# A change to a kernel

A Trainium2 kernel in raw Bass. Each change is traced through the code before it is run; then its result is given, and at the end why.

## The inputs

From the reference program:

~~~python
kernel_name = 'mk_prb_d1_jaxref_r8_01c802'
~~~

The reference program's inputs, by name, type and shape:

~~~text
L0_attn_x: float32 [32, 256, 128]
L0_attn_wq: float32 [128, 1024]
L0_attn_wk: float32 [128, 256]
L0_attn_wv: float32 [128, 256]
L0_attn_wr: float32 [128, 64]
L0_attn_wo: float32 [1024, 128]
L0_ffn_Win: float32 [128, 64]
L0_ffn_bin_: float32 [64]
L0_ffn_W1: float32 [64, 16]
L0_ffn_b1: float32 [64, 16]
L0_ffn_W2: float32 [64, 16]
L0_ffn_b2: float32 [64]
L0_ffn_Wout: float32 [64, 128]
L0_ffn_bout: float32 [128]
~~~

## The kernel

This version passes the check below. Parts that the changes do not touch are left out, as marked.

~~~python
import concourse.bass as bass
from concourse import mybir
from contextlib import ExitStack
import numpy as np
B, N, E = 32, 256, 128
NH, NKV, D, ND = 16, 4, 64, 4
# ... lines 7 to 12 stand in the diff
EPS = 1.0e-5
ROUND = 12582912.0
TURN = 6.283185
C_ID, C_TRI, C_BEFORE, C_FREQ, C_COLS = 0, 128, 256, 384, 385
# ... lines 17 to 25 left out
def routed_attention_block(nc, x, wq, wk, wv, wr, wo, Win, bin_, W1, b1, W2, b2, Wout, bout, consts, out):
# ... lines 27 to 29 left out
    with ctx:
        def sb(name, shape, dt=fp32):
            return ctx.enter_context(nc.sbuf_tensor(name, shape, dt))
        def sem(name):
            return ctx.enter_context(nc.semaphore(name))
        cst = sb("cst", [128, C_COLS])
        ident = cst[:, C_ID:C_ID + 128]
        ident_bf = sb("ident_bf", [128, 128], bf16)
# ... lines 38 to 41 left out
        quarter = sb("quarter", [128, 1])
# ... lines 43 to 49 left out
        wo_sb = sb("wo_sb", [128, HP, E])
        win_sb = sb("win_sb", [128, M])
        wout_sb = sb("wout_sb", [128, NB, E])
        bin_sb = sb("bin_sb", [128, 1])
        b2_sb = sb("b2_sb", [128, 1])
        w1_sb = sb("w1_sb", [128, INNER])
        b1_sb = sb("b1_sb", [128, INNER])
# ... lines 57 to 77 left out
        smax = sb("smax", [128, NB * NH, 1])
        ssum = sb("ssum", [128, NB * NH, 1])
        wslot = sb("wslot", [128, 2, NB, NH, 2])
        pos_bf = sb("pos_bf", [128, NB * NH, 2], bf16)
# ... lines 82 to 88 stand in the diff
        neg_s = sb("neg_s", [128, 2, 3, 512])
        neg_max = sb("neg_max", [128, 2, 4])
        expd = sb("expd", [128, 2, 3, 512])
        total = sb("total", [128, 2, 4])
        recip = sb("recip", [128, 2, 4])
        coef = sb("coef", [128, 2, 4])
        sums = sb("sums", [128, 2, 768])
# ... lines 96 to 103 stand in the diff
        res = sb("res", [128, 2, NB, E])
        wk_in = prod[:, 0, 0, 0:NKV * D]
        st = expd[:, 0, 0, 0:B * NB * 6].rearrange("p (t c) -> p t c", c=6)
        def pb(name):
            return ctx.enter_context(nc.psum_tensor(name, [128, 512], fp32))
        p_score = [pb(f"p_score{u}") for u in range(3)]
        p_q, p_k, p_misc, p_pt, p_y = (pb(n) for n in ("p_q", "p_k", "p_misc", "p_pt", "p_y"))
        consts_in, weights_in = sem("consts_in"), sem("weights_in")
        x_all_in, norm_step, std_ready = sem("x_all_in"), sem("norm_step"), sem("std_ready")
        norm_sync, weights_made, consts_made = sem("norm_sync"), sem("weights_made"), sem("consts_made")
        zeroed, stats_read = sem("zeroed"), sem("stats_read")
        x_ln_in = [sem("x_ln_in0"), sem("x_ln_in1")]
        x_res_in = [sem("x_res_in0"), sem("x_res_in1")]
        stored = [sem("stored0"), sem("stored1")]
        xn_made, xnT_mm, xnT_made = sem("xn_made"), sem("xnT_mm"), sem("xnT_made")
        logits_mm, logits_made, sT_made = sem("logits_mm"), sem("logits_made"), sem("sT_made")
        route_step, mem_made, slot_made, slot_exp = sem("route_step"), sem("mem_made"), sem("slot_made"), sem("slot_exp")
        diff_made, wslot_made = sem("diff_made"), sem("wslot_made")
        pos_mm, pos_sel, pos_made = sem("pos_mm"), sem("pos_sel"), sem("pos_made")
        code_mm, code_made = sem("code_mm"), sem("code_made")
        v_mm, v_made = sem("v_mm"), sem("v_made")
        turn_mm, turn_made, whole_made = sem("turn_mm"), sem("turn_made"), sem("whole_made")
        frac_made, abs_made, table_made = sem("frac_made"), sem("abs_made"), sem("table_made")
# ... lines 127 to 132 stand in the diff
        relu_made, g_step = sem("relu_made"), sem("g_step")
        pe_waited, dve_waited = sem("pe_waited"), sem("dve_waited")
        out_mm, out_read, out_made = sem("out_mm"), sem("out_read"), sem("out_made")
        WEIGHT_LOADS = 7 + 6 * NB
        x_tok = x.rearrange("b (n p) e -> p b n e", p=128)
        out_tok = out.rearrange("b (n p) e -> p b n e", p=128)
# ... lines 139 to 145 stand in the diff
            return b * 8 + (16 - 8 * par)
        def body(eng, steps, prologue):
            prologue()
            steps(0, 0, True)
            with eng.Fori(0, (B - 2) // 2) as i:
# ... lines 151 to 160 left out
        def _(sp):
            def load_ln(nb, par):
                wait(sp, xn_made, nb - 1)
                sp.dma_start(x_ln[:, par], x_tok[:, bass.ds(nb, 1)]).then_inc(x_ln_in[par], 16)
            def place(b, hp, par):
                H, r = b * HP + hp, hp % 2
                wait(sp, rot_made, 2 * H + 2)
                wait(sp, score_mm, 6 * H - 6)
                if hp == 0:
                    sp.wait_ge(code_made, 2 * b + 2)
                for h in range(2):
                    sp.dma_start(qk[64 * h:64 * h + 64, r, :, h, :], rot[64 * h:64 * h + 64, r]).then_inc(qk_in[r], 16)
# ... lines 173 to 181 stand in the diff
                sp.dma_start(wk_in, wk).then_inc(weights_in, 16)
                sp.dma_start(wv_sb[:, :], wv).then_inc(weights_in, 16)
                sp.dma_start(wr_sb[:, :], wr).then_inc(weights_in, 16)
                sp.dma_start(wo_sb[:, :, :], wo.rearrange("(h p) e -> p h e", p=128)).then_inc(weights_in, 16)
                sp.dma_start(win_sb[:, :], Win).then_inc(weights_in, 16)
                sp.dma_start(bout_sb[:, :], bout.rearrange("(o e) -> o e", o=1).broadcast_to([128, E])).then_inc(weights_in, 16)
                col = lambda v: v.rearrange("(m o) -> m o", o=1)
                for blk in range(NB):
                    rows = slice(64 * blk, 64 * blk + 64)
                    for dst, src in ((w1_sb, W1), (b1_sb, b1), (w2_sb, W2)):
                        sp.dma_start(dst[rows, :], src).then_inc(weights_in, 16)
                    sp.dma_start(bin_sb[rows, :], col(bin_)).then_inc(weights_in, 16)
                    sp.dma_start(b2_sb[rows, :], col(b2)).then_inc(weights_in, 16)
                load_ln(0, 0)
                sp.dma_start(x_res[:, 0], x_tok[:, 0:1]).then_inc(x_res_in[0], 16)
# ... lines 197 to 208 stand in the diff
                        if more:
# ... lines 210 to 219 stand in the diff
            sp.wait_ge(stored[0], 16 * (B // 2))
            sp.wait_ge(stored[1], 16 * (B // 2))
        @block.tensor
        def _(pe):
# ... lines 224 to 230 stand in the diff
            def logits(nb, par):
                pe.wait_ge(xnT_made, nb + 1)
                for blk in range(NB):
                    mm(p_misc[:, 64 * blk:64 * blk + 64], xnT[:, par, 128 * blk:128 * blk + 128], wr_sb[:, :],
                       start=True, stop=True)
                for blk in range(NB):
                    last = mm(p_misc[64 * blk:64 * blk + 64, 128:256], win_sb[:, :],
                              xnT[:, par, 128 * blk:128 * blk + 128], start=True, stop=True)
                last.then_inc(logits_mm, 1)
# ... lines 240 to 246 stand in the diff
                last.then_inc(v_mm, 1)
            def positions(nb, par):
                pe.wait_ge(mem_made, nb + 1)
                pe.wait_ge(v_made, nb + 1)
                m = mem_bf[:, :, :].rearrange("p (n h) d -> p n (h d)", n=NB)
                mm(p_misc[:, 0:64], before_bf[:, :], m[:, 0], start=True, stop=True)
                mm(p_misc[:, 64:128], ones_bf[:, :], m[:, 0], start=True, stop=False)
                mm(p_misc[:, 64:128], before_bf[:, :], m[:, 1], start=False, stop=True).then_inc(pos_mm, 1)
            def codes(nb, par):
                pe.wait_ge(slot_made, nb + 1)
                pe.wait_ge(pos_sel, nb + 1)
                pe.sem_inc(pe_waited, 1)
                for s in range(2):
                    for blk in range(NB):
# ... lines 261 to 277 stand in the diff
                pe.wait_ge(xnT_made, b + 1)
                wait(pe, q_prod, H)
                mm(p_q[:, 0:256], wq_sb[:, 128 * hp:128 * hp + 128], xnT[:, par], start=True, stop=True)
                mm(p_q[:, 256:512], wq_rot[:, 128 * hp:128 * hp + 128], xnT[:, par], start=True, stop=True).then_inc(q_mm, 1)
                if hp % 2 == 0:
                    wait(pe, k_prod, H)
# ... lines 284 to 287 left out
            def scores(b, g):
# ... lines 289 to 293 left out
                wait(pe, score_neg, 3 * G - 2)
                for s in range(2):
                    last = mm(p_score[0][:, 256 * s:256 * s + 256], q[:, 256 * s:256 * s + 128], key[:, :, 0:128],
                              start=True, stop=True)
                last.then_inc(score_mm, 1)
                for s in range(2):
                    wait(pe, score_neg, 3 * G - 1 + s)
                    mm(p_score[1 + s][:, :], q[:, 256 * s + 128:256 * s + 256], key, start=True, stop=True).then_inc(score_mm, 1)
            def transpose_probs(b, g):
                G = b * NH + g
                pe.wait_ge(probs_made, G + 1)
                wait(pe, pt_made, G)
                for j in range(3):
                    last = nc.tensor.transpose(p_pt[:, 128 * j:128 * j + 128], probs[:, g % 2, 128 * j:128 * j + 128], ident)
                last.then_inc(pt_mm, 1)
            def mix_values(b, g, par):
                G, h, kv = b * NH + g, g % 2, g // (NH // NKV)
                pe.wait_ge(pt_made, G + 1)
                pe.wait_ge(v_made, b + 1)
                if h == 0:
                    wait(pe, yT_made, b * HP + g // 2)
# ... lines 315 to 331 stand in the diff
                pe.wait_ge(weights_in, 16 * WEIGHT_LOADS)
                pe.wait_ge(weights_made, 5)
                transpose_x(0, 0)
                logits(0, 0)
# ... lines 336 to 349 stand in the diff
                    if there:
                        transpose_probs(lb, g)
                    lb, g, there = lagged(b, k, 4)
                    if there:
                        mix_values(lb, g, par if k >= 4 else 1 - par)
                    if k < NH and k % 2 == 1:
                        hp = (k + 3) // 2
                        if hp < HP:
                            project(b, hp, par)
                        elif more:
                            project(b + 1, hp - HP, 1 - par)
                    if more and k == 0:
# ... lines 362 to 378 stand in the diff
            def keep_xT(nb, par):
# ... lines 380 to 391 stand in the diff
                fn(v_sb[:, par].rearrange("p n d -> p (n d)"), p_misc[:, :], ACT.Copy).then_inc(v_made, 1)
            def slot_exps(nb):
                act.wait_ge(diff_made, nb + 1)
                wait(act, wslot_made, nb)
                fn(se[:, :, :], sv[:, :, :], ACT.Exp).then_inc(slot_exp, 1)
            def keep_codes(nb, par):
                act.wait_ge(code_mm, nb + 1)
                for r in range(2):
# ... lines 400 to 420 stand in the diff
                wait(act, slots_added, 2 * G - 3)
                wait(act, probs_made, G - 1)
                for s in range(2):
                    last = fn(expd[:, r, 0, 256 * s:256 * s + 256], neg_s[:, r, 0, 256 * s:256 * s + 256], ACT.Exp,
                              bias=neg_max[:, r, s:s + 1], scale=-1.0, accum_out=total[:, r, s:s + 1])
                last.then_inc(exp_made, 1)
                wait(act, slots_added, 2 * G - 2)
                for s in range(2):
                    act.wait_ge(score_neg, 3 * G + 2 + s)
                    fn(expd[:, r, 1 + s, :], neg_s[:, r, 1 + s, :], ACT.Exp, bias=neg_max[:, r, 2 + s:3 + s], scale=-1.0,
                       accum_out=total[:, r, 2 + s:3 + s]).then_inc(exp_made, 1)
            def keep_probsT(b, g):
                G = b * NH + g
# ... lines 434 to 460 stand in the diff
                    lb, g, there = lagged(b, k, 3)
                    if there:
# ... lines 463 to 487 stand in the diff
            tt, ts, stt = nc.vector.tensor_tensor, nc.vector.tensor_scalar, nc.vector.scalar_tensor_tensor
            lgv = lg[:, :, :]
            def norm(nb, par):
                dve.wait_ge(x_ln_in[par], loads_of(nb, par))
                wait(dve, xnT_mm, nb)
                for blk in range(NB):
                    t = nb * NB + blk
                    last = ts(xn[:, blk, :], x_ln[:, par, blk, :], mean[:, bass.ds(t, 1)], rstd[:, bass.ds(t, 1)],
                              ALU.subtract, ALU.mult)
# ... lines 497 to 503 stand in the diff
                    dve.wait_ge(route_step, nb * STEPS + count[0])
                if part == 0:
                    dve.wait_ge(logits_made, nb + 1)
                    wait(dve, pos_mm, nb)
                    wait(dve, code_mm, nb)
                    l = lambda a, b_: lgv[:, :, a:b_]
                    tt(ge0[:, :, :], l(0, 1).broadcast_to([128, NB * NH, 3]), l(1, 4), ALU.is_ge)
# ... lines 511 to 513 left out
                    tt(win[:, :, 1:2], ge1[:, :, 0:1], ge1[:, :, 1:2], ALU.add)
                    step(tt(win[:, :, 2:4], ge0[:, :, 1:3], ge1[:, :, :], ALU.add))
                    tt(win[:, :, 0:1], win[:, :, 0:1], ge0[:, :, 2:3], ALU.add)
                    tt(win[:, :, 1:2], win[:, :, 1:2], ge0[:, :, 0:1], ALU.subtract)
                    tt(win[:, :, 2:3], win[:, :, 2:3], ge2[:, :, :], ALU.subtract)
                    step(tt(win[:, :, 3:4], win[:, :, 3:4], ge2[:, :, :], ALU.add))
                    for n, (op, bound) in enumerate(((ALU.is_ge, 2.0), (ALU.is_ge, 1.0), (ALU.is_le, 0.0), (ALU.is_le, 1.0))):
# ... lines 521 to 526 stand in the diff
                    step(tt(slot[:, 0, :, 2:3], mem[:, :, 2:3], low[:, :, :], ALU.is_gt))
                    step(tt(slot[:, 1], mem[:, :, :], slot[:, 0], ALU.subtract))
                    ins = tt(sel[:, :, 0, :], slot[:, 0], lgv, ALU.mult)
                    ins.then_inc(slot_made, 1)
                    step(tt(sel[:, :, 1, :], slot[:, 1], lgv, ALU.mult))
                    step(nc.vector.tensor_reduce(sv[:, :, :], sel[:, :, :, :], AX.X, ALU.add))
                    step(tt(smax[:, :, :], sv[:, :, 0:1], sv[:, :, 1:2], ALU.max))
                    assert count[0] == 10
                    tt(sv[:, :, :], sv[:, :, :], smax[:, :, :].broadcast_to([128, NB * NH, 2]), ALU.subtract).then_inc(diff_made, 1)
                else:
# ... lines 537 to 540 left out
                    tt(w, se[:, :, :], ssum[:, :, :].broadcast_to([128, NB * NH, 2]), ALU.mult).then_inc(wslot_made, 1)
                    dve.wait_ge(pos_mm, nb + 1)
                    pos = p_misc[:, 0:128].rearrange("p (a d) -> p a d", d=ND)
                    tt(sel[:, :, 0, :], pos, slot[:, 0], ALU.mult)
                    tt(sel[:, :, 1, :], pos, slot[:, 1], ALU.mult).then_inc(pos_sel, 1)
# ... lines 546 to 562 stand in the diff
                    wait(dve, rot_made, 2 * H - 1 + what)
                    for c in range(2):
                        last = tt(prod[:, what, c].rearrange("p (s i) -> p s i", s=2),
                                  bank[:, 256 * c:256 * c + 256].rearrange("p (o i) -> p o i", o=1).broadcast_to([128, 2, N]),
                                  table[:, c], ALU.mult)
                    last.then_inc(prod_done, 1)
            def negate(b, g):
# ... lines 570 to 572 left out
                wait(dve, exp_made, 3 * G - 5)
                dve.sem_inc(dve_waited, 1)
                for s in range(2):
                    cols = slice(256 * s, 256 * s + 256)
                    last = ttr(out=neg_s[:, r, 0, cols], in0=p_score[0][:, cols], in1=causal0[:, :, :].rearrange("p t j -> p (t j)"),
                               scale=-SCALE, scalar=3.0e38, op0=ALU.add, op1=ALU.min, accum_out=neg_max[:, r, s:s + 1])
                last.then_inc(score_neg, 1)
                for s in range(2):
                    dve.wait_ge(score_mm, 3 * G + 2 + s)
                    wait(dve, exp_made, 3 * G - 4 + s)
                    dve.sem_inc(dve_waited, 1)
                    ttr(out=neg_s[:, r, 1 + s, :], in0=p_score[1 + s][:, :], in1=causal1[:, :, :].rearrange("p t j -> p (t j)"),
                        scale=-SCALE, scalar=3.0e38, op0=ALU.add, op1=ALU.min,
                        accum_out=neg_max[:, r, 2 + s:3 + s]).then_inc(score_neg, 1)
            def combine(b, g, par):
# ... lines 588 to 591 left out
                tt(coef[:, r].rearrange("p (n s) -> p n s", n=NB), wslot[:, par, :, g, :],
                   recip[:, r].rearrange("p (n s) -> p n s", n=NB), ALU.mult).then_inc(coef_step, 1)
                dve.wait_ge(coef_step, 4 * G + 2)
                dve.wait_ge(slots_added, 2 * G + 2)
                wait(dve, pt_mm, G - 1)
                p0, p1 = probs[:, r, 0:128], probs[:, r, 128:384]
                ts(p0, sums[:, r, 0:128], coef[:, r, 0:1], None, ALU.mult).then_inc(coef_step, 1)
                ts(p1, sums[:, r, 256:512], coef[:, r, 2:3], None, ALU.mult).then_inc(coef_step, 1)
                dve.wait_ge(coef_step, 4 * G + 3)
# ... lines 601 to 617 stand in the diff
                for blk in range(NB):
                    last = tt(res[:, par, blk, :], part[:, blk, :], bout_sb[:, :], ALU.add)
                last.then_inc(out_made, 1)
            def prologue():
                dve.wait_ge(consts_in, 16)
                for dst, src in ((ident_bf, ident), (before_bf, cst[:, C_BEFORE:C_BEFORE + 128])):
                    nc.vector.tensor_copy(dst[:, :], src).then_inc(consts_made, 1)
                nc.vector.memset(ones_bf[:, :], 1.0).then_inc(consts_made, 1)
                nc.vector.memset(quarter[:, :], float(np.pi / 2))
                nc.vector.memset(eps[:, :], EPS)
                nc.vector.memset(causal1[:, :, 0:128], 0.0)
                nc.vector.memset(slot[:, :, :, :], 0.0)
                tri = cst[:, C_TRI:C_TRI + 128]
                for t in range(2):
# ... lines 632 to 638 stand in the diff
                        nc.vector.bn_stats(st[:, bass.ds(tile, 1), :].rearrange("p a b -> p (a b)"),
                                           stage[:, bass.ds(tile * 128, 128)]).then_inc(stats_read, 1)
                dve.wait_ge(stats_read, B * NB)
# ... lines 642 to 653 left out
                ts(vb[:, :], va[:, :], 1.0 / E, None, ALU.mult).then_inc(norm_sync, 1)
# ... lines 655 to 658 left out
                step(tt(vb[:, :], rstd[:, :], rstd[:, :], ALU.mult))
                step(tt(vb[:, :], vb[:, :], va[:, :], ALU.mult))
                step(ts(vb[:, :], vb[:, :], -0.5, 1.5, ALU.mult, ALU.add))
                step(tt(rstd[:, :], rstd[:, :], vb[:, :], ALU.mult))
# ... lines 663 to 676 stand in the diff
                        negate(b, k)
# ... lines 678 to 715 stand in the diff
                for what, prod_done in enumerate((q_prod, k_prod)):
                    pool.wait_ge(prod_done, H + 1)
                    tt(rot[:, r, what], prod[:, what, 0], prod[:, what, 1], ALU.add).then_inc(rot_made, 1)
            def add_slots(b, g):
                G, r = b * NH + g, g % 2
                pool.wait_ge(exp_made, 3 * G + 1)
                wait(pool, probs_made, G - 1)
                e = expd[:, r, 0].rearrange("p (s t j) -> p s t j", s=2, t=2)
                tt(sums[:, r, 0:256].rearrange("p (s j) -> p s j", s=2), e[:, :, 0], e[:, :, 1], ALU.add).then_inc(slots_added, 1)
                pool.wait_ge(exp_made, 3 * G + 3)
                tt(sums[:, r, 256:768].rearrange("p (s j) -> p s j", s=2), expd[:, r, 1:3, 0:256], expd[:, r, 1:3, 256:512],
                   ALU.add).then_inc(slots_added, 1)
            def prologue():
                nc.gpsimd.memset(wout_sb[:, :, :], 0.0).then_inc(zeroed, 1)
                nc.gpsimd.memset(qk[:, :, :, :, :], 0.0).then_inc(zeroed, 1)
                pool.wait_ge(weights_in, 16 * WEIGHT_LOADS)
                halves = lambda t: t.rearrange("p (h c f) -> p h c f", c=2, f=F)
                q_from, q_to = halves(wq_sb[:, :]), halves(wq_rot[:, :])
                nc.gpsimd.tensor_scalar(q_to[:, :, 0], q_from[:, :, 1], -1.0, None, ALU.mult).then_inc(weights_made, 1)
                nc.gpsimd.tensor_copy(q_to[:, :, 1], q_from[:, :, 0]).then_inc(weights_made, 1)
                k_from = halves(wk_in)
                both = lambda v: v.rearrange("p h (o f) -> p h o f", o=1).broadcast_to([128, NKV, 2, v.shape[-1]])
# ... lines 738 to 745 stand in the diff
                    lb, g, there = lagged(b, k, 1)
                    if there:
                        add_slots(lb, g)
                    if k < NH and k % 2 == 0:
                        hp = (k + 2) // 2
                        if hp < HP:
# ... lines 752 to 760 stand in the diff
def kernel(**inputs):
    import numpy as _np
    import concourse.bacc as _bacc
# ... lines 764 to 777 left out
~~~

## The check

Each version is built for the chip and then run in the instruction-level simulator with its race detector on. The run must end, and the outputs must be finite and agree with the reference within bounds. A version can fail by a data race, a semaphore race, a deadlock, NaN or inf, wrong values, a read of memory that it has not written, or a refusal by the build. The simulator fills memory that was never written with NaN and refuses most reads of bytes that still belong to an earlier tile.

## Change 1, to the kernel above

~~~diff
--- before.py
+++ after.py
@@ -7,6 +7,8 @@
 HP = NH // 2
 NB = N // 128
 F = D // 2
+GH = 128 // F
+NG = NH // GH
 M, INNER = 64, 16
 SCALE = float(D) ** -0.5
 BIG = 1.0e9
@@ -82,7 +84,8 @@
         code = sb("code", [64, 2, 2, 2 * N])
         turns = sb("turns", [128, 2, 2 * N])
         whole = sb("whole", [128, 2, 2 * N])
-        cs = sb("cs", [128, 2, HP, 2, 2 * N])
+        cs = sb("cs", [128, 2, NG, 2, 2 * N])
+        pair_cs = sb("pair_cs", [128, 2, 2, 2 * N])
         prod = sb("prod", [128, 2, 2, 2 * N])
         rot = sb("rot", [128, 2, 2, 2 * N])
         qk = sb("qk", [128, 2, 2, 2, 2 * N])
@@ -96,8 +99,8 @@
         probs = sb("probs", [128, 2, 384])
         probsT = sb("probsT", [128, 2, 384])
         v_sb = sb("v_sb", [128, 2, NB, NKV * D])
-        yT = sb("yT", [128, HP, N])
-        sT = sb("sT", [128, 128])
+        yT = sb("yT", [128, 2, HP, N])
+        sT = sb("sT", [128, 2, 128])
         hT = sb("hT", [128, 4, 128])
         gT = sb("gT", [128, 2, 128])
         part = sb("part", [128, NB, E])
@@ -127,6 +130,7 @@
         q_mm, k_mm, q_prod, k_prod = sem("q_mm"), sem("k_mm"), sem("q_prod"), sem("k_prod")
         rot_made = sem("rot_made")
         qk_in = [sem("qk_in0"), sem("qk_in1")]
+        pair_cs_in = [sem("pair_cs_in0"), sem("pair_cs_in1")]
         score_mm, score_neg, exp_made, slots_added = sem("score_mm"), sem("score_neg"), sem("exp_made"), sem("slots_added")
         coef_step, probs_made, pt_mm, pt_made = sem("coef_step"), sem("probs_made"), sem("pt_mm"), sem("pt_made")
         y_mm, yT_made = sem("y_mm"), sem("yT_made")
@@ -139,7 +143,6 @@
         def wait(eng, s, value):
             if not (isinstance(value, int) and value <= 0):
                 eng.wait_ge(s, value)
-        TURNS = {7: (0,), 8: (1, 2), 9: (3, 4), 10: (5, 6), 11: (7,)}
         def first(b):
             return isinstance(b, int) and b == 0
         def loads_of(b, par):
@@ -173,9 +176,19 @@
                     head = 2 * hp + h
                     c0 = 64 - 64 * h
                     sp.dma_start(qk[c0:c0 + ND, r, :, h, :], code[ND * head:ND * head + ND, par]).then_inc(qk_in[r], 16)
+            def replicate(b, hp, par):
+                H, r = b * HP + hp, hp % 2
+                sp.wait_ge(table_made, 4 * b + (2 if hp < GH // 2 else 4))
+                wait(sp, q_prod, H - 1)
+                wait(sp, k_prod, H - 1)
+                for h in range(2):
+                    rows = cs[64 * (hp % 2) + F * h:64 * (hp % 2) + F * h + F, par, hp // 2]
+                    for half in range(2):
+                        to = 64 * h + F * half
+                        sp.dma_start(pair_cs[to:to + F, r], rows).then_inc(pair_cs_in[r], 16)
             def prologue():
                 sp.dma_start(cst[:, :], consts).then_inc(consts_in, 16)
-                stage = cs[:, 1].rearrange("p a b c -> p (a b c)").rearrange("p (t n e) -> p t n e", t=B, n=NB)
+                stage = cs[:, :, :, :, :].rearrange("p q a b c -> p (q a b c)").rearrange("p (t n e) -> p t n e", t=B, n=NB)
                 for q in range(4):
                     sp.dma_start(stage[:, 8 * q:8 * q + 8], x_tok[:, 8 * q:8 * q + 8]).then_inc(x_all_in, 16)
                 sp.dma_start(wq_sb[:, :], wq).then_inc(weights_in, 16)
@@ -197,12 +210,24 @@
                 sp.wait_ge(zeroed, 2)
                 for blk in range(NB):
                     sp.dma_start(wout_sb[64 * blk:64 * blk + 64, blk, :], Wout).then_inc(weights_in, 16)
+                replicate(0, 0, 0)
+                replicate(0, 1, 0)
                 place(0, 0, 0)
             def steps(b, par, more):
                 for k in range(NH):
                     if k == 0 and more:
                         load_ln(b + 1, 1 - par)
-                    if k == 7:
+                    if k % 2 == 0 and k < NH - 2:
+                        place(b, k // 2 + 1, par)
+                    if k == NH - 2 and more:
+                        place(b + 1, 0, 1 - par)
+                    if k % 2 == 0:
+                        hp = k // 2 + 2
+                        if hp < HP:
+                            replicate(b, hp, par)
+                        elif more:
+                            replicate(b + 1, hp - HP, 1 - par)
+                    if k == NH - 1:
                         if not first(b):
                             sp.wait_ge(out_made, b)
                             sp.dma_start(out_tok[:, bass.ds(b - 1, 1)], res[:, 1 - par]).then_inc(stored[1 - par], 16)
@@ -210,10 +235,6 @@
                             if not first(b):
                                 sp.wait_ge(stored[1 - par], loads_of(b - 1, 1 - par))
                             sp.dma_start(x_res[:, 1 - par], x_tok[:, bass.ds(b + 1, 1)]).then_inc(x_res_in[1 - par], 16)
-                    if k % 2 == 0 and k < NH - 2:
-                        place(b, k // 2 + 1, par)
-                    if k == NH - 2 and more:
-                        place(b + 1, 0, 1 - par)
             body(sp, steps, prologue)
             sp.wait_ge(out_made, B)
             sp.dma_start(out_tok[:, B - 1:B], res[:, (B - 1) % 2]).then_inc(stored[(B - 1) % 2], 16)
@@ -224,7 +245,7 @@
             mm = nc.tensor.matmul
             def transpose_x(nb, par):
                 pe.wait_ge(xn_made, nb + 1)
-                wait(pe, turn_made, HP * nb)
+                wait(pe, out_read, nb - 2)
                 for blk in range(NB):
                     last = nc.tensor.transpose(p_misc[:, 128 * blk:128 * blk + 128], xn[:, blk, :], ident)
                 last.then_inc(xnT_mm, 1)
@@ -240,7 +261,6 @@
             def values(nb, par):
                 pe.wait_ge(logits_made, nb + 1)
                 pe.wait_ge(sT_made, nb + 1)
-                wait(pe, out_read, nb - 1)
                 for blk in range(NB):
                     last = mm(p_misc[:, 256 * blk:256 * blk + 256], xnT[:, par, 128 * blk:128 * blk + 128],
                               wv_sb[:, :], start=True, stop=True)
@@ -261,17 +281,17 @@
                         at = 256 * s + 128 * blk
                         last = nc.tensor.transpose(p_misc[0:64, at:at + 128], slot[:, s, NH * blk:NH * blk + NH, :].rearrange("p h d -> p (h d)"), ident)
                 last.then_inc(code_mm, 1)
-            def turn(nb, hp):
-                if hp == 0:
+            def turn(nb, t):
+                if t == 0:
                     pe.wait_ge(pos_made, nb + 1)
                     pe.wait_ge(code_made, 2 * nb + 2)
-                wait(pe, turn_made, HP * nb + hp)
+                wait(pe, turn_made, NG * nb + t)
                 for s in range(2):
                     for blk in range(NB):
                         at = 256 * s + 128 * blk
-                        for h in range(2):
-                            one = pos_bf[:, NH * blk + 2 * hp + h, s:s + 1].broadcast_to([128, D])
-                            last = mm(p_misc[64 * h:64 * h + 64, at:at + 128], one, ident_bf[:, :], start=True, stop=True)
+                        for h in range(GH):
+                            one = pos_bf[:, NH * blk + GH * t + h, s:s + 1].broadcast_to([128, F])
+                            last = mm(p_misc[F * h:F * h + F, at:at + 128], one, ident_bf[:, :], start=True, stop=True)
                 last.then_inc(turn_mm, 1)
             def project(b, hp, par):
                 H = b * HP + hp
@@ -315,17 +335,13 @@
                 rows, vs = slice(64 * h, 64 * h + 64), slice(D * kv, D * kv + D)
                 mm(p_y[rows, 0:256], v_sb[:, par, 0, vs], probsT[:, g % 2, 0:256], start=True, stop=False)
                 mm(p_y[rows, 128:256], v_sb[:, par, 1, vs], probsT[:, g % 2, 256:384], start=False, stop=True).then_inc(y_mm, 1)
-            def project_out(b, par, *bank_read):
-                for s, value in bank_read:
-                    pe.wait_ge(s, value)
+            def project_out(b, par, blk):
                 pe.wait_ge(yT_made, HP * b + HP)
                 pe.wait_ge(g_step, INNER * (b + 1))
-                for blk in range(NB):
-                    o = p_misc[:, 128 * blk:128 * blk + 128]
-                    for hp in range(HP):
-                        mm(o, yT[:, hp, 128 * blk:128 * blk + 128], wo_sb[:, hp, :], start=(hp == 0), stop=False)
-                    last = mm(o, gT[:, par, :], wout_sb[:, blk, :], start=False, stop=True)
-                last.then_inc(out_mm, 1)
+                o = p_misc[:, 128 * blk:128 * blk + 128]
+                for hp in range(HP):
+                    mm(o, yT[:, par, hp, 128 * blk:128 * blk + 128], wo_sb[:, hp, :], start=(hp == 0), stop=False)
+                mm(o, gT[:, par, :], wout_sb[:, blk, :], start=False, stop=True).then_inc(out_mm, 1)
             def prologue():
                 pe.wait_ge(consts_in, 16)
                 pe.wait_ge(consts_made, 3)
@@ -336,14 +352,12 @@
                 values(0, 0)
                 positions(0, 0)
                 codes(0, 0)
-                for hp in range(HP):
-                    turn(0, hp)
+                for t in range(NG):
+                    turn(0, t)
                 project(0, 0, 0)
                 project(0, 1, 0)
             def steps(b, par, more):
                 for k in range(NH + (0 if more else 4)):
-                    if more and 7 <= k < 11:
-                        turn(b + 1, 2 * (k - 7))
                     if k < NH:
                         scores(b, k)
                     lb, g, there = lagged(b, k, 3)
@@ -362,17 +376,26 @@
                         transpose_x(b + 1, 1 - par)
                     if more and k == 1:
                         logits(b + 1, 1 - par)
-                    if k == 4 and not first(b):
-                        project_out(b - 1, 1 - par, *(((logits_made, b + 2), (sT_made, b + 2)) if more else ((turn_made, HP * B),)))
+                    if more and k == 2:
+                        values(b + 1, 1 - par)
+                    if more and k == 3:
+                        positions(b + 1, 1 - par)
                     if more and k == 5:
-                        values(b + 1, 1 - par)
-                        positions(b + 1, 1 - par)
-                    if more and k == 6:
                         codes(b + 1, 1 - par)
-                    if more and 7 <= k < 11:
-                        turn(b + 1, 2 * (k - 7) + 1)
+                    if more and 6 <= k < 6 + NG:
+                        turn(b + 1, k - 6)
+                    if k == 11 and not first(b):
+                        if more:
+                            pe.wait_ge(turn_made, NG * (b + 2))
+                        else:
+                            pe.wait_ge(out_read, b - 1)
+                        project_out(b - 1, 1 - par, 0)
+                    if k == 12 and not first(b):
+                        project_out(b - 1, 1 - par, 1)
             body(pe, steps, prologue)
-            project_out(B - 1, (B - 1) % 2, (out_read, B - 1))
+            pe.wait_ge(out_read, B - 1)
+            for blk in range(NB):
+                project_out(B - 1, (B - 1) % 2, blk)
         @block.scalar
         def _(act):
             fn = nc.scalar.activation
@@ -380,12 +403,12 @@
                 act.wait_ge(xnT_mm, nb + 1)
                 wait(act, q_mm, HP * (nb - 1))
                 fn(xnT[:, par], p_misc[:, 0:256], ACT.Copy).then_inc(xnT_made, 1)
-            def keep_logits(nb):
+            def keep_logits(nb, par):
                 act.wait_ge(logits_mm, nb + 1)
                 wait(act, wslot_made, nb)
-                wait(act, relu_made, INNER * nb)
+                wait(act, relu_made, INNER * (nb - 1))
                 fn(lg[:, :, :].rearrange("p a d -> p (a d)"), p_misc[:, 0:128], ACT.Copy).then_inc(logits_made, 1)
-                fn(sT[:, :], p_misc[:, 128:256], ACT.Identity, bias=bin_sb[:, 0:1]).then_inc(sT_made, 1)
+                fn(sT[:, par], p_misc[:, 128:256], ACT.Identity, bias=bin_sb[:, 0:1]).then_inc(sT_made, 1)
             def keep_values(nb, par):
                 act.wait_ge(v_mm, nb + 1)
                 wait(act, y_mm, NH * (nb - 1))
@@ -400,21 +423,22 @@
                     wait(act, qk_in[r], 64 * (HP // 2) * (nb - 1))
                 fn(code[:, par, 0, :], p_misc[0:64, :], ACT.Copy, scale=-1.0, bias=1.0).then_inc(code_made, 1)
                 fn(code[:, par, 1, :], p_misc[0:64, :], ACT.Copy, scale=-BIG).then_inc(code_made, 1)
-            def keep_turns(nb, hp):
-                act.wait_ge(turn_mm, HP * nb + hp + 1)
-                wait(act, frac_made, HP * nb + hp - 1)
-                fn(turns[:, hp % 2], p_misc[:, :], ACT.Copy, scale=cst[:, C_FREQ:C_FREQ + 1]).then_inc(turn_made, 1)
+            def keep_turns(nb, t):
+                act.wait_ge(turn_mm, NG * nb + t + 1)
+                wait(act, frac_made, NG * nb + t - 1)
+                fn(turns[:, t % 2], p_misc[:, :], ACT.Copy, scale=cst[:, C_FREQ:C_FREQ + 1]).then_inc(turn_made, 1)
             def trig(nb, par):
-                act.wait_ge(abs_made, HP * (nb + 1))
-                act.wait_ge(frac_made, HP * (nb + 1))
-                cos, sin = cs[:, par, :, 0, :], cs[:, par, :, 1, :]
-                fn(cos, cos, ACT.Sin, bias=quarter[:, 0:1], scale=-TURN).then_inc(table_made, 1)
-                fn(sin, sin, ACT.Sin, scale=TURN).then_inc(table_made, 1)
-            def relus(nb, js):
+                for groups in (slice(0, 1), slice(1, NG)):
+                    if groups.start == 0:
+                        act.wait_ge(abs_made, NG * (nb + 1))
+                    cos, sin = cs[:, par, groups, 0, :], cs[:, par, groups, 1, :]
+                    fn(cos, cos, ACT.Sin, bias=quarter[:, 0:1], scale=-TURN).then_inc(table_made, 1)
+                    fn(sin, sin, ACT.Sin, scale=TURN).then_inc(table_made, 1)
+            def relus(b, par, js):
                 for j in js:
-                    act.wait_ge(sT_made, nb + 1)
-                    wait(act, g_step, INNER * nb + j - 3)
-                    fn(hT[:, j % 4], sT[:, :], ACT.Relu, bias=b1_sb[:, j:j + 1], scale=w1_sb[:, j:j + 1]).then_inc(relu_made, 1)
+                    act.wait_ge(sT_made, b + 1)
+                    wait(act, g_step, INNER * b + j - 3)
+                    fn(hT[:, j % 4], sT[:, par], ACT.Relu, bias=b1_sb[:, j:j + 1], scale=w1_sb[:, j:j + 1]).then_inc(relu_made, 1)
             def exps(b, g):
                 G, r = b * NH + g, g % 2
                 act.wait_ge(score_neg, 3 * G + 1)
@@ -434,27 +458,28 @@
                 act.wait_ge(pt_mm, G + 1)
                 wait(act, y_mm, G - 1)
                 fn(probsT[:, g % 2], p_pt[:, 0:384], ACT.Copy).then_inc(pt_made, 1)
-            def keep_yT(b, hp):
+            def keep_yT(b, hp, par):
                 act.wait_ge(y_mm, 2 * (b * HP + hp) + 2)
                 if hp == 0:
-                    wait(act, out_mm, b)
-                fn(yT[:, hp], p_y[:, 0:256], ACT.Copy).then_inc(yT_made, 1)
+                    wait(act, out_mm, NB * (b - 1))
+                fn(yT[:, par, hp], p_y[:, 0:256], ACT.Copy).then_inc(yT_made, 1)
             def prologue():
                 act.wait_ge(norm_sync, 1)
                 fn(vc[:, :], vb[:, :], ACT.Sqrt, bias=eps[:, 0:1]).then_inc(std_ready, 1)
                 keep_xT(0, 0)
-                keep_logits(0)
+                keep_logits(0, 0)
                 keep_values(0, 0)
                 slot_exps(0)
                 keep_codes(0, 0)
-                for hp in range(HP):
-                    keep_turns(0, hp)
+                for t in range(NG):
+                    keep_turns(0, t)
                 trig(0, 0)
-                relus(0, range(INNER))
             def steps(b, par, more):
                 for k in range(NH + (0 if more else 4)):
-                    if more and 7 <= k < 11:
-                        keep_turns(b + 1, 2 * (k - 7))
+                    if more and k == 4:
+                        slot_exps(b + 1)
+                    if more and k == 12:
+                        trig(b + 1, 1 - par)
                     lb, g, there = lagged(b, k, 1)
                     if there:
                         exps(lb, g)
@@ -463,25 +488,21 @@
                         keep_probsT(lb, g)
                     lb, g, there = lagged(b, k, 4)
                     if there and g % 2 == 1:
-                        keep_yT(lb, g // 2)
+                        keep_yT(lb, g // 2, par if k >= 4 else 1 - par)
+                    if 2 <= k < 2 + INNER // 2:
+                        relus(b, par, range(2 * (k - 2), 2 * (k - 2) + 2))
                     if not more:
                         continue
                     if k == 0:
                         keep_xT(b + 1, 1 - par)
                     if k == 1:
-                        keep_logits(b + 1)
+                        keep_logits(b + 1, 1 - par)
+                    if k == 2:
+                        keep_values(b + 1, 1 - par)
                     if k == 5:
-                        keep_values(b + 1, 1 - par)
-                        slot_exps(b + 1)
-                    if k == 6:
                         keep_codes(b + 1, 1 - par)
-                    if 7 <= k < 11:
-                        keep_turns(b + 1, 2 * (k - 7) + 1)
-                    if k == 12:
-                        trig(b + 1, 1 - par)
-                    if k in (2, 3, 4, 8):
-                        j = (2, 3, 4, 8).index(k)
-                        relus(b + 1, range(4 * j, 4 * j + 4))
+                    if 6 <= k < 6 + NG:
+                        keep_turns(b + 1, k - 6)
             body(act, steps, prologue)
         @block.vector
         def _(dve):
@@ -497,7 +518,7 @@
                 last.then_inc(xn_made, 1)
             def route(nb, par, part):
                 STEPS = 12
-                count = [0 if part == 0 else 10]
+                count = [(0, 4, 10)[part]]
                 def step(ins):
                     count[0] += 1
                     ins.then_inc(route_step, 1)
@@ -521,6 +542,7 @@
                         last = ts(mem[:, :, n:n + 1], win[:, :, n:n + 1], bound, None, op)
                     step(last)
                     nc.vector.tensor_copy(mem_bf[:, :, :], mem[:, :, :]).then_inc(mem_made, 1)
+                elif part == 1:
                     nc.vector.tensor_copy(slot[:, 0, :, 0:1], mem[:, :, 0:1])
                     tt(slot[:, 0, :, 1:2], mem[:, :, 1:2], mem[:, :, 0:1], ALU.is_gt)
                     step(tt(low[:, :, :], mem[:, :, 0:1], mem[:, :, 1:2], ALU.add))
@@ -546,17 +568,17 @@
                     dve.wait_ge(pos_sel, nb + 1)
                     with nc.allow_low_precision(reason="positions are integers below 256, exact in bf16"):
                         nc.vector.tensor_reduce(pos_bf[:, :, :], sel[:, :, :, :], AX.X, ALU.add).then_inc(pos_made, 1)
-            def rounds(nb, hp):
-                dve.wait_ge(turn_made, HP * nb + hp + 1)
-                wait(dve, frac_made, HP * nb + hp - 1)
-                ts(whole[:, hp % 2], turns[:, hp % 2], ROUND, -ROUND, ALU.add, ALU.add).then_inc(whole_made, 1)
-            def absolutes(nb, par, hp):
-                dve.wait_ge(frac_made, HP * nb + hp + 1)
-                stt(cs[:, par, hp, 0, :], cs[:, par, hp, 1, :], -1.0, cs[:, par, hp, 1, :], ALU.mult, ALU.max).then_inc(abs_made, 1)
-            def rotate(b, hp, par):
+            def rounds(nb, t):
+                dve.wait_ge(turn_made, NG * nb + t + 1)
+                wait(dve, frac_made, NG * nb + t - 1)
+                ts(whole[:, t % 2], turns[:, t % 2], ROUND, -ROUND, ALU.add, ALU.add).then_inc(whole_made, 1)
+            def absolutes(nb, par, t):
+                dve.wait_ge(frac_made, NG * nb + t + 1)
+                stt(cs[:, par, t, 0, :], cs[:, par, t, 1, :], -1.0, cs[:, par, t, 1, :], ALU.mult, ALU.max).then_inc(abs_made, 1)
+            def rotate(b, hp):
                 H = b * HP + hp
-                dve.wait_ge(table_made, 2 * b + 2)
-                table = cs[:, par, hp].rearrange("p c (s i) -> p c s i", s=2)
+                dve.wait_ge(pair_cs_in[hp % 2], 64 * (b * (HP // 2) + hp // 2 + 1))
+                table = pair_cs[:, hp % 2].rearrange("p c (s i) -> p c s i", s=2)
                 for what, (bank, mm_done, n, prod_done) in enumerate(((p_q, q_mm, H + 1, q_prod),
                                                                       (p_k, k_mm, b * (HP // 2) + hp // 2 + 1, k_prod))):
                     dve.wait_ge(mm_done, n)
@@ -601,17 +623,17 @@
                 stt(p0, sums[:, r, 128:256], coef[:, r, 1:2], p0, ALU.mult, ALU.add)
                 dve.wait_ge(coef_step, 4 * G + 4)
                 stt(p1, sums[:, r, 512:768], coef[:, r, 3:4], p1, ALU.mult, ALU.add).then_inc(probs_made, 1)
-            def gate(nb, par, js):
+            def gate(b, par, js):
                 for j in js:
-                    dve.wait_ge(relu_made, INNER * nb + j + 1)
+                    dve.wait_ge(relu_made, INNER * b + j + 1)
                     if j == 0:
-                        wait(dve, out_mm, nb - 1)
+                        wait(dve, out_mm, NB * (b - 1))
                         ts(gT[:, par], hT[:, 0], w2_sb[:, 0:1], b2_sb[:, 0:1], ALU.mult, ALU.add).then_inc(g_step, 1)
                     else:
-                        dve.wait_ge(g_step, INNER * nb + j)
+                        dve.wait_ge(g_step, INNER * b + j)
                         stt(gT[:, par], hT[:, j % 4], w2_sb[:, j:j + 1], gT[:, par], ALU.mult, ALU.add).then_inc(g_step, 1)
             def finish(b, par):
-                dve.wait_ge(out_mm, b + 1)
+                dve.wait_ge(out_mm, NB * (b + 1))
                 dve.wait_ge(x_res_in[par], loads_of(b, par))
                 tt(part[:, :, :], p_misc[:, 0:256].rearrange("p (n e) -> p n e", n=NB), x_res[:, par], ALU.add).then_inc(out_read, 1)
                 dve.wait_ge(out_read, b + 1)
@@ -632,7 +654,7 @@
                     nc.vector.tensor_copy(causal0[:, t], tri)
                     nc.vector.tensor_copy(causal1[:, t, 128:256], tri)
                 dve.wait_ge(x_all_in, 64)
-                stage = cs[:, 1].rearrange("p a b c -> p (a b c)")
+                stage = cs[:, :, :, :, :].rearrange("p q a b c -> p (q a b c)")
                 with dve.Fori(0, B * NB // 8) as i:
                     for t in range(8):
                         tile = i * 8 + t
@@ -663,14 +685,14 @@
                 norm(0, 0)
                 route(0, 0, 0)
                 route(0, 0, 1)
-                for hp in range(HP):
-                    rounds(0, hp)
-                    if hp >= 1:
-                        absolutes(0, 0, hp - 1)
-                absolutes(0, 0, HP - 1)
-                rotate(0, 0, 0)
+                route(0, 0, 2)
+                for t in range(NG):
+                    rounds(0, t)
+                    if t >= 1:
+                        absolutes(0, 0, t - 1)
+                absolutes(0, 0, NG - 1)
+                rotate(0, 0)
                 dve.wait_ge(weights_in, 16 * WEIGHT_LOADS)
-                gate(0, 0, range(INNER))
             def steps(b, par, more):
                 for k in range(NH + (0 if more else 2)):
                     if k < NH:
@@ -678,38 +700,35 @@
                     if k < NH and k % 2 == 0:
                         hp = (k + 2) // 2
                         if hp < HP:
-                            rotate(b, hp, par)
+                            rotate(b, hp)
                         elif more:
-                            rotate(b + 1, 0, 1 - par)
+                            rotate(b + 1, 0)
                     lb, g, there = lagged(b, k, 2)
                     if there:
                         combine(lb, g, par if k >= 2 else 1 - par)
-                    if k == 5 and not first(b):
+                    if 3 <= k < 3 + INNER // 2:
+                        gate(b, par, range(2 * (k - 3), 2 * (k - 3) + 2))
+                    if k == 13 and not first(b):
                         finish(b - 1, 1 - par)
                     if not more:
                         continue
                     if k == 0:
                         norm(b + 1, 1 - par)
-                    if k == 1:
-                        route(b + 1, 1 - par, 0)
-                    if k == 6:
-                        route(b + 1, 1 - par, 1)
-                    for hp in TURNS.get(k - 1, ()):
-                        absolutes(b + 1, 1 - par, hp)
-                    for hp in TURNS.get(k, ()):
-                        rounds(b + 1, hp)
-                    if k in (3, 4, 5, 9):
-                        j = (3, 4, 5, 9).index(k)
-                        gate(b + 1, 1 - par, range(4 * j, 4 * j + 4))
+                    if 2 <= k < 5:
+                        route(b + 1, 1 - par, k - 2)
+                    if 8 <= k < 8 + NG:
+                        absolutes(b + 1, 1 - par, k - 8)
+                    if 7 <= k < 7 + NG:
+                        rounds(b + 1, k - 7)
             body(dve, steps, prologue)
             finish(B - 1, (B - 1) % 2)
         @block.gpsimd
         def _(pool):
             tt = nc.gpsimd.tensor_tensor
-            def part_turns(nb, par, hp):
-                pool.wait_ge(whole_made, HP * nb + hp + 1)
+            def part_turns(nb, par, t):
+                pool.wait_ge(whole_made, NG * nb + t + 1)
                 wait(pool, k_prod, HP * (nb - 1))
-                tt(cs[:, par, hp, 1, :], turns[:, hp % 2], whole[:, hp % 2], ALU.subtract).then_inc(frac_made, 1)
+                tt(cs[:, par, t, 1, :], turns[:, t % 2], whole[:, t % 2], ALU.subtract).then_inc(frac_made, 1)
             def add_rotated(b, hp):
                 H, r = b * HP + hp, hp % 2
                 wait(pool, qk_in[r], 64 * (b * (HP // 2) + hp // 2))
@@ -738,8 +757,8 @@
                 nc.gpsimd.tensor_copy(wk_two[:, :, :, :], both(wk_in.rearrange("p (h d) -> p h d", h=NKV))).then_inc(weights_made, 1)
                 nc.gpsimd.tensor_scalar(wk_rot[:, :, :, 0:F], both(k_from[:, :, 1]), -1.0, None, ALU.mult).then_inc(weights_made, 1)
                 nc.gpsimd.tensor_copy(wk_rot[:, :, :, F:D], both(k_from[:, :, 0])).then_inc(weights_made, 1)
-                for hp in range(HP):
-                    part_turns(0, 0, hp)
+                for t in range(NG):
+                    part_turns(0, 0, t)
                 add_rotated(0, 0)
             def steps(b, par, more):
                 for k in range(NH + (0 if more else 1)):
@@ -752,9 +771,8 @@
                             add_rotated(b, hp)
                         elif more:
                             add_rotated(b + 1, 0)
-                    if more:
-                        for hp in TURNS.get(k, ()):
-                            part_turns(b + 1, 1 - par, hp)
+                    if more and 7 <= k < 7 + NG:
+                        part_turns(b + 1, 1 - par, k - 7)
             body(pool, steps, prologue)
 _INS = ["L0_attn_x", "L0_attn_wq", "L0_attn_wk", "L0_attn_wv", "L0_attn_wr", "L0_attn_wo", "L0_ffn_Win", "L0_ffn_bin_",
         "L0_ffn_W1", "L0_ffn_b1", "L0_ffn_W2", "L0_ffn_b2", "L0_ffn_Wout", "L0_ffn_bout"]
~~~

### Trace

1. The diff, in order:
- `GH = 4`, `NG = 4` are added.
- `cs` shrinks to [128,2,4,2,512]; `pair_cs` [128,2,2,512] and `pair_cs_in` are new; `yT` and `sT` gain a parity.
- `TURNS` goes.
- SP: `replicate` is added, `stage` spans all of `cs`, and the store moves to k = 15.
- PE: `transpose_x` waits on `out_read`, `values` loses a wait, `turn` writes four 32-row blocks, `project_out` splits by `blk`, and the p_misc schedule moves.
- ACT: `keep_logits`, `keep_turns`, `trig`, `relus`, `keep_yT` change; relus run for the current b.
- DVE: route has three parts; `rounds`, `absolutes`, `rotate`, `gate`, `finish` change.
- Pool: `part_turns` counts by NG.

2. Space and stage. `cs` falls from 64 KiB to 32 KiB per partition; `pair_cs` takes 8 KiB, `yT` 8 KiB more, `sT` 512 B more: the net falls. `stage` needs 32*2*128 = 8192 floats and `cs` holds 2*4*2*512 = 8192: an exact fit. It now covers parity 0, which `part_turns(0,0,t)` writes in the prologue. That waits on `whole_made`, raised by `rounds` after the DVE passed `stats_read`. Closed.

3. Does `pair_cs` hold the right rows? Group t = hp//2, head 2hp+h = 4t + 2(hp%2) + h, row 32 times the last two terms = `64*(hp%2)+F*h`. Each goes to both halves of 64h. `turn` puts head GH*t+h at F*h. The frequency constants are left out; the weights are rotated by halves of F, which fits a period of 32 rows, so no fault is shown. All bytes of a slot are written by four DMAs, 64 counts.

4. Turn's operands. `p_misc[F*h:F*h+F]` starts at 0, 32, 64, 96 with 32 output rows. The Trainium skill's TensorE page allows column tiles at those starts. Each matmul has start and stop, so clearing bits over bank and quadrant loses no partial sum. Legal.

5. Order on `pair_cs`. Write: `replicate` H waits `q_prod` and `k_prod` >= H-1, so rotations through H-2, the last reader of slot r, are over. Read: `rotate` waits 64*(4b+hp//2+1): 64 for H=0 and H=1 on their own semaphores, 128 for H=2, 256 for b=0, hp=6. Can another DMA fill the count early? The next replicate on that slot is issued only after the rotation that consumed the full count, so no. The DMA page's warning about two transfers sharing a semaphore is met because all four are waited for together.

6. Order on `cs`. `table_made` rises four per batch: 4b+2 for group 0 (hp 0, 1), 4b+4 for the rest. `trig` waits for all `abs_made`; each absolute waited for its frac, so dropping the `frac_made` wait loses nothing. Rewriting `cs[par]` in `part_turns` waits `k_prod` HP*(nb-1); those rotations followed the arrival of their replicas, so the DMA reads are over. Closed.

7. SP deadlock? Step b, k=12: `place(b,7)`, then `replicate(b+1,0)` waiting for `table_made` 4(b+1)+2. ACT gives that at its k=12 head, needing absolutes t=3 at the DVE's k=11 end, whose `negate(b,11)` needs exps(9), ACT k=10. The DVE needs the replica at k=14 in `rotate(b+1,0)`; `rotate(b,7)` at k=12 uses one issued at SP k=10. SP k=14 then places H of b+1, hp 0. SP k=15 waits `out_made` b, from `finish(b-1)` at DVE k=13 after PE k=12. No cycle.

8. p_misc in step b: transpose k=0, logits 1, values 2, positions 3, codes 5, turns 6–9, project_out 11 and 12, finish 13. `values` waits `logits_made` and `sT_made`; `positions` waits `v_made`; `codes` waits `pos_sel`; `turn` waits `code_made` and then `turn_made`. `project_out` waits `turn_made` NG*(b+2). Both blocks' groups run without other p_misc matmuls between them, and block 0 is complete before block 1 clears bits.

9. Does `transpose_x` race with the last `keep_turns`? In step 1 `out_read` >= 0 is free, and step 0 had no `project_out`. But `xn_made` 3 comes from `norm(2)`, after the DVE's `rounds(1,3)`, which waited `turn_made` 8. Ordered. For later steps `out_read` b-1 means `finish(b-2)` has read. In step 31, `out_read` 30 covers `finish(29)`; the tail waits for 31. Closed.

10. `keep_values(b+1)` at ACT k=2 waits `y_mm` NH*b, which includes head 15 of b-1, mixed at PE k=3. Does PE block first? At k=3 the mix precedes `positions`, which is what waits for `v_made`; the mix needs `keep_probsT(15)`, which ACT does at k=2 before `keep_values`. PE's `values` at k=2 needs only ACT k=1. No cycle.

11. Route. Part 1 has six visible steps (low, slot, slot difference, sel, reduce, smax); `assert count[0] == 10` with start 4 agrees. Part 1 at DVE k=3 gives `diff_made`; ACT's `slot_exps` heads k=4; part 2 at DVE k=4 uses it; codes at PE k=5 needs `pos_sel`. DVE k=3 needs relus of ACT k=2, which precede `keep_values`. `pos_bf` is rewritten after the DVE saw all earlier turns read through `turn_made`.

12. Gate and relu. At ACT k the later j = 2k-3 needs 2k-6 gate steps, done at DVE k-1. `sT[1-par]` is rewritten at k=1, after relus of b-1 on the same engine and by `relu_made` INNER*b. `gT[par]` waits `out_mm` NB*(b-1), as does `yT[par]` at hp 0: projections through b-2, both blocks. `project_out(b-1)` reads 1-par and waits `yT_made` HP*b and `g_step` INNER*b. `finish(c)` waits NB*(c+1). Counts agree.

13. x_res and res. The load of x_res for b+1 follows `out_made` b, so `finish(b-1)` has read the slot, and follows `stored` for that parity, so res is free when a later finish sees `x_res_in`. Turn buffers keep depth two: `keep_turns` t=2 waits frac of t=0, Pool k=7, before ACT k=8's need.

14. The forecast is a pass. The riskiest access is the replicated table's slot reuse, closed by `wait(sp, q_prod, H - 1)` and `wait(sp, k_prod, H - 1)`; second is `transpose_x` in step 1, closed through `xn_made`. What remains is the unseen frequency column and the builder's view of a tile at row 96.

Verdict before the run: it passes the check (chance of passing: 83 in 100).

### Result

The version passed the check.

## Why change 1 passed

A near version deadlocked:

~~~text
DeadlockException: Deadlock detected!
simulate(): machine quiescent with 17 timeline(s) still parked — deadlock:
  Core 0: DVE waits for PE, PE waits for DVE.
  The program has branches, so an instruction said to be still to come may never run.
  Core 0: DVE is stuck at I-6051 (TensorScalarPtr, kernel.py:632): out_mm (Sem164) is 0 and must be >= 2. PE I-1736 (Matmult, kernel.py:344) would add 1, but comes 193 instructions after I-1427, where PE is stuck; 7 more instructions would add to it.
[cut]
~~~

From that version to this one (the hunks that bear on the fault; 4 others are left out):

~~~diff
--- before.py
+++ after.py
@@ -101,5 +101,5 @@
         v_sb = sb("v_sb", [128, 2, NB, NKV * D])
         yT = sb("yT", [128, 2, HP, N])
-        sT = sb("sT", [128, 128])
+        sT = sb("sT", [128, 2, 128])
         hT = sb("hT", [128, 4, 128])
         gT = sb("gT", [128, 2, 128])
@@ -404,10 +404,10 @@
                 wait(act, q_mm, HP * (nb - 1))
                 fn(xnT[:, par], p_misc[:, 0:256], ACT.Copy).then_inc(xnT_made, 1)
-            def keep_logits(nb):
+            def keep_logits(nb, par):
                 act.wait_ge(logits_mm, nb + 1)
                 wait(act, wslot_made, nb)
-                wait(act, relu_made, INNER * nb)
+                wait(act, relu_made, INNER * (nb - 1))
                 fn(lg[:, :, :].rearrange("p a d -> p (a d)"), p_misc[:, 0:128], ACT.Copy).then_inc(logits_made, 1)
-                fn(sT[:, :], p_misc[:, 128:256], ACT.Identity, bias=bin_sb[:, 0:1]).then_inc(sT_made, 1)
+                fn(sT[:, par], p_misc[:, 128:256], ACT.Identity, bias=bin_sb[:, 0:1]).then_inc(sT_made, 1)
             def keep_values(nb, par):
                 act.wait_ge(v_mm, nb + 1)
@@ -435,9 +435,9 @@
                     fn(cos, cos, ACT.Sin, bias=quarter[:, 0:1], scale=-TURN).then_inc(table_made, 1)
                     fn(sin, sin, ACT.Sin, scale=TURN).then_inc(table_made, 1)
-            def relus(nb, js):
+            def relus(b, par, js):
                 for j in js:
-                    act.wait_ge(sT_made, nb + 1)
-                    wait(act, g_step, INNER * nb + j - 3)
-                    fn(hT[:, j % 4], sT[:, :], ACT.Relu, bias=b1_sb[:, j:j + 1], scale=w1_sb[:, j:j + 1]).then_inc(relu_made, 1)
+                    act.wait_ge(sT_made, b + 1)
+                    wait(act, g_step, INNER * b + j - 3)
+                    fn(hT[:, j % 4], sT[:, par], ACT.Relu, bias=b1_sb[:, j:j + 1], scale=w1_sb[:, j:j + 1]).then_inc(relu_made, 1)
             def exps(b, g):
                 G, r = b * NH + g, g % 2
@@ -491,4 +490,6 @@
                     if there and g % 2 == 1:
                         keep_yT(lb, g // 2, par if k >= 4 else 1 - par)
+                    if 2 <= k < 2 + INNER // 2:
+                        relus(b, par, range(2 * (k - 2), 2 * (k - 2) + 2))
                     if not more:
                         continue
@@ -503,6 +504,4 @@
                     if 6 <= k < 6 + NG:
                         keep_turns(b + 1, k - 6)
-                    if 2 <= k < 2 + INNER // 2:
-                        relus(b + 1, range(2 * (k - 2), 2 * (k - 2) + 2))
             body(act, steps, prologue)
         @block.vector
@@ -625,12 +624,12 @@
                 dve.wait_ge(coef_step, 4 * G + 4)
                 stt(p1, sums[:, r, 512:768], coef[:, r, 3:4], p1, ALU.mult, ALU.add).then_inc(probs_made, 1)
-            def gate(nb, par, js):
+            def gate(b, par, js):
                 for j in js:
-                    dve.wait_ge(relu_made, INNER * nb + j + 1)
+                    dve.wait_ge(relu_made, INNER * b + j + 1)
                     if j == 0:
-                        wait(dve, out_mm, NB * (nb - 1))
+                        wait(dve, out_mm, NB * (b - 1))
                         ts(gT[:, par], hT[:, 0], w2_sb[:, 0:1], b2_sb[:, 0:1], ALU.mult, ALU.add).then_inc(g_step, 1)
                     else:
-                        dve.wait_ge(g_step, INNER * nb + j)
+                        dve.wait_ge(g_step, INNER * b + j)
                         stt(gT[:, par], hT[:, j % 4], w2_sb[:, j:j + 1], gT[:, par], ALU.mult, ALU.add).then_inc(g_step, 1)
             def finish(b, par):
@@ -709,4 +707,6 @@
                     if there:
                         combine(lb, g, par if k >= 2 else 1 - par)
+                    if 3 <= k < 3 + INNER // 2:
+                        gate(b, par, range(2 * (k - 3), 2 * (k - 3) + 2))
                     if k == 13 and not first(b):
                         finish(b - 1, 1 - par)
@@ -721,6 +721,4 @@
                     if 7 <= k < 7 + NG:
                         rounds(b + 1, k - 7)
-                    if 3 <= k < 3 + INNER // 2:
-                        gate(b + 1, 1 - par, range(2 * (k - 3), 2 * (k - 3) + 2))
             body(dve, steps, prologue)
             finish(B - 1, (B - 1) % 2)
~~~

The riskiest point is where `gate` runs relative to `project_out`. Its first tap overwrites `gT[:, par]`, so it executes `wait(dve, out_mm, NB * (b - 1))`.

In this version step b calls `gate(b, par, ...)` from DVE k = 3. The wait needs the projections through b-2, and PE issued the last of those in step b-1, at k = 11 and 12. At b = 1 the value is 0; at b = 2 it is 2, both already supplied.

The near version called `gate(b + 1, 1 - par, ...)` at the same k, so the same expression asked for NB * b. At b = 1 that is 2. Those two increments come from `project_out(0, ...)` at PE k = 11 and 12 of that very step. PE cannot get there, because later scores need `score_neg` from the DVE, parked at k = 3. The message fits: DVE stuck on a TensorScalarPtr, `out_mm` 0, needing 2, with PE's increment still ahead. Line 632, counted from the hunk header `-625,12`, is the `ts` in the j == 0 branch; `finish` uses `tt` after its wait. The deciding rule is in-order issue on each engine plus the wait values, from the code and the message.

Moving the relus to the current batch makes them read `sT` after `keep_logits(b+1)` has written; the parity in `sT[:, par]` and `INNER * (nb - 1)` keep that safe.

On a chip. No chip run of this version is shown, and a pass in the simulator leaves that open.

The trace in hindsight. The forecast was right. No step is stated falsely. Step 12 came closest to deciding: it derived that `out_mm` NB*(b-1) means "projections through b-2", and step 8 put `project_out` at k = 11 and 12. Together they exclude the near version's cycle, but the trace never joined them as a deadlock question about `gate`; step 7 tested the SP queue and step 10 the `keep_values` wait. Step 14 named the replica slots as riskiest, which the near run does not bear on. Step 11's starting count of 4 rests on left-out lines of part 0, though its six visible steps and the assert agree. The pass settles, for the checker, the doubts about the frequency column and the tile at row 96.

To carry over. When a projection is moved later in a pipelined step, list each wait on its completion semaphore and check that the producing engine can issue the awaited increments without anything that follows the wait on the waiter's own queue. If consumers shift by a batch as a result and then read their source buffer after the next batch's write of it, check that this buffer has a parity.
